# A change to a kernel

A Trainium2 kernel in raw Bass. Each change is traced through the code before it is run; then its result is given, and at the end why.

## The inputs

From the reference program:

~~~python
kernel_name = 'mk_gnn_preln_d4_gnn_r32_7f8534'
~~~

The reference program's inputs, by name, type and shape:

~~~text
x: float32 [3125, 256]
src: int32 [50000]
dst: int32 [50000]
edge_weight: float32 [50000]
L0_gnn_eps: float32 [1]
L0_gnn_W1: float32 [256, 256]
L0_gnn_b1: float32 [256]
L0_gnn_g1: float32 [256]
L0_gnn_be1: float32 [256]
L0_gnn_W2: float32 [256, 256]
L0_gnn_b2: float32 [256]
L0_gnn_g2: float32 [256]
L0_gnn_be2: float32 [256]
L1_gnn_W1: float32 [256, 256]
L1_gnn_b1: float32 [256]
L1_gnn_W2: float32 [512, 256]
L1_gnn_b2: float32 [256]
L1_gnn_Wl: float32 [512, 256]
L1_gnn_bl: float32 [256]
L1_gnn_root_idx: int32 [128]
L2_gnn_W: float32 [256, 256]
L2_gnn_b: float32 [256]
L3_gnn_W1: float32 [256, 1024]
L3_gnn_att_src1: float32 [4, 256]
L3_gnn_att_dst1: float32 [4, 256]
L3_gnn_b1: float32 [1024]
L3_gnn_gn_w: float32 [1024]
L3_gnn_gn_b: float32 [1024]
L3_gnn_gn_ms: float32 [1024]
L3_gnn_W2: float32 [1024, 256]
L3_gnn_att_src2: float32 [1, 256]
L3_gnn_att_dst2: float32 [1, 256]
L3_gnn_b2: float32 [256]
~~~

## The kernel

This version passes the check below. Parts that the changes do not touch are left out, as marked.

~~~python
from contextlib import ExitStack
import concourse.bass as bass
from concourse import mybir
ALU = mybir.AluOpType
ACT = mybir.ActivationFunctionType
F32 = mybir.dt.float32
BF16 = mybir.dt.bfloat16
# ... lines 8 to 13 stand in the diff
NB = N // Q
D = 256
KT = D // 128
E = 50000
EP = 128
# ... lines 19 to 27 left out
CT = WIDE // 128
# ... lines 29 to 40 left out
HALF = [(0, 13), (13, 12)]
COLS = [nj * Q for j0, nj in HALF]
CHUNKS = [[(0, 4 * Q), (4 * Q, 4 * Q), (8 * Q, 4 * Q), (12 * Q, Q)], [(0, 4 * Q), (4 * Q, 4 * Q), (8 * Q, 4 * Q)]]
MGROUPS = [[(0, 4), (4, 4), (8, 4), (12, 1)], [(0, 4), (4, 4), (8, 4)]]
PAIRS_OF = [[(b, min(2, nj - b)) for b in range(0, nj, 2)] for j0, nj in HALF]
# ... lines 46 to 48 left out
PB = NB // PARTS
PW = PB * Q
LCHUNKS = [(0, 3 * Q), (3 * Q, 2 * Q)]
PUNITS = [(g, part) for g in range(len(SIZES)) for part in range(PARTS)]
def slots_of(units):
    slot, width, count, prior = [], [], [], []
    at, user, uses = 0, {}, [0] * 4
    for i, (g, part) in enumerate(units):
# ... lines 57 to 67 left out
        at = (at + w) % 4
    return slot, width, count, prior, uses
SLOT, WIDTH, COUNT, PRIOR, USES = slots_of(PUNITS)
LAYERS = 6
TS = 3
CS = 3
STEPS = 2 * HEADS
LCR = 6
HCR = 6
# ... lines 77 to 86 stand in the diff
    def value(self):
        return self.n if self.iv is None else self.iv * self.per + self.n
    def mark(self, ins):
        self.n += 1
        ins.then_inc(self.sem, 1)
    def join(self, but=0):
        self.eng.wait_ge(self.sem, self.value() - but)
# ... lines 94 to 104 left out
def gnn_stack(nc, x, src, dst, edge_weight, eps0, W01, b01, g01, be01, W02, b02, g02, be02,
              W11, b11, W12, b12, Wl1, bl1, root_idx, W2, b2, W31, as31, ad31, b31, gnw, gnb, gnms,
              W32, as32, ad32, b32, out):
    with ExitStack() as ctx:
        sems = {}
        def S(name):
            if name not in sems:
                sems[name] = ctx.enter_context(nc.semaphore(name))
            return sems[name]
        def sb(name, shape, dt=F32):
            return ctx.enter_context(nc.sbuf_tensor(name, shape, dt))
        pairs = nc.dram_tensor("pairs", (TRASH + (2 * SC + 1) * 128, 2), F32, kind="Internal").ap()
        wt_d = nc.dram_tensor("wt_d", (NB, 128, N), F32, kind="Internal").ap()
        ct_d = nc.dram_tensor("ct_d", (NB, 128, N), U16, kind="Internal").ap()
        uv_d = [nc.dram_tensor(f"uv{s}_d", (HEADS + 1, 2, COLS[s]), F32, kind="Internal").ap() for s in range(2)]
        WCH = [(h0 * Q + o, w) for h, (h0, nh) in enumerate(HALF) for o, w in CHUNKS[h]]
# ... lines 121 to 135 stand in the diff
        LW = COLS[0]
        HW = LW // 2 + 1
# ... lines 138 to 142 left out
        def stage_at(i):
            s, h = divmod(SLOT[i], 2)
            w = WSTF[s][:, h * 2 * PW:(h + WIDTH[i]) * 2 * PW]
            c = CSTF[s][:, h * PW:(h + WIDTH[i]) * PW].bitcast(U16)
# ... lines 147 to 153 stand in the diff
        pjunk = PT[:, 4 * D:4 * D + 4 * Q]
        LC = [R[:, TR * LW + s * HW:TR * LW + (s + 1) * HW].bitcast(U16) for s in range(LCR)]
# ... lines 156 to 159 left out
        yT = Fb[:, N:N + YR * 4 * Q].rearrange("p (s c) -> p s c", s=YR)
        aggT = [t[:, 0:2 * LW].rearrange("p (k c) -> p k c", k=KT) for t in (Xf, Fb)]
# ... lines 162 to 168 stand in the diff
        gst = wB[:, 0:CT * NYC * 6].rearrange("p (t c s) -> p t c s", t=CT, c=NYC)
# ... lines 170 to 175 left out
        cols = sb("cols", [128, 6, KT])
# ... lines 177 to 179 left out
        ones = sb("ones", [128, 128])
# ... lines 181 to 183 left out
        node = sb("node", [128, NB])
# ... lines 185 to 190 stand in the diff
        bst = sb("bst", [128, KT, 7, 6])
        mv = sb("mv", [128, CT, 2])
        aff = sb("aff", [128, 6, CT])
# ... lines 194 to 196 left out
        iota = ag[:, :, :].rearrange("p a f -> p (a f)")[:, 0:4 * Q]
# ... lines 198 to 250 left out
        ps = ctx.enter_context(nc.psum_tensor("ps", [128, 8, 512], F32))
# ... lines 252 to 255 left out
        NE = HALF[0][1]
        CBE = [(j, min(4, NE - j)) for j in range(0, NE, 4)]
        CBL = [(j, min(4, NB - j)) for j in range(NE, NB, 4)]
        QG = [(k, j, nj) for j, nj in CBL for k in range(KT)]
        EARLY = [(j, half) for j in range(NE) for half in range(2)]
# ... lines 261 to 267 stand in the diff
        EARLY_MAX = {}
        for j in range(14, NB):
            n0 = sum(len(v) for v in EARLY_MAX.values())
# ... lines 271 to 278 left out
        def items(k):
# ... lines 280 to 284 left out
            for c in range(nc_ + 1):
                if c < nc_:
                    seq += [("mid", c, co) for co in range(KT)]
                if c:
                    seq += [("bn", b0, nb) for b0, nb in PAIRS_OF[h] if 4 * (c - 1) <= b0 < 4 * c]
# ... lines 290 to 295 stand in the diff
        PLAN[1][0] = [2]
        for k in range(LAYERS):
            at = 1 if k + 1 < 4 else 2
# ... lines 299 to 302 left out
            if k == 1:
# ... lines 304 to 312 stand in the diff
            if k == 4:
# ... lines 314 to 320 left out
        for a_, (it, k) in enumerate(AUX):
# ... lines 322 to 325 left out
        EVA = [sum(4 if i % 2 == 0 else 3 for i in range(k)) for k in range(LAYERS + 1)]
        EVD = [3 * k for k in range(LAYERS + 1)]
# ... lines 328 to 341 left out
        base, total = {}, 0
        for stage_name, groups in (("hw", len(HW_SEQ)), ("y2", KT * len(NCH)), ("l0", len(JP)),
                                   ("h5", len(QG)), ("z3", NB)):
            base[stage_name] = total
# ... lines 346 to 351 stand in the diff
            half = k % 2
# ... lines 353 to 363 left out
        DQ = [(2, 0, 2 * Q), (2, 1, 0)]
# ... lines 365 to 384 left out
        LNP = [(0, 0, NB), (1, 0, NB)] + [(l,) + HALF[h] for l in (2, 3) for h in range(2)]
        LNAT = 9
        WLOADS = 25
        def lnpart(l, half):
            return l if l < 2 else 2 * l - 2 + half
        NCHH = [(HALF[h][0] * Q + o, w) for h in range(2) for o, w in CHUNKS[h]]
        colb = sb("colb", [128, 2 * KT])
        @block.sync
        def _(sp):
# ... lines 394 to 401 left out
            def features_in():
                for p0, p1 in PART:
# ... lines 404 to 410 stand in the diff
            sp.dma_start(pairs[TRASH:TRASH + (2 * SC + 1) * 128, :].rearrange("(p c) t -> p (c t)", p=128),
                         R[:, 0:2 * (2 * SC + 1)]).then_inc(S("zero_tail"), 16)
# ... lines 413 to 464 left out
            sp.wait_ge(S("deg_done"), len(PUNITS))
# ... lines 466 to 471 stand in the diff
                if q >= TS:
                    sp.wait_ge(S("l12_pe"), q - TS + 1)
                sp.dma_start(TL[q % TS][:, 0:w], wt_d[j, :, c0:c0 + w]).then_inc(S(f"t_in{q % TS}"), 16)
                if q in SCAN_AT:
                    m = SCAN_AT[q]
                    if m >= CS:
                        sp.wait_ge(S("cn_made"), m - CS + 1)
                    count_load(m, m % NB, m // NB)
            for q in range(4 * NB, 6 * NB):
# ... lines 481 to 490 stand in the diff
            def uv_rows(n, row, half, set_):
# ... lines 492 to 504 left out
            def result_out(p, i):
                y0 = first_of(p) + 1 + len(CHUNKS[p % 2])
                if y0 <= i < y0 + 2 * len(CHUNKS[p % 2]):
# ... lines 508 to 514 stand in the diff
                sp.wait_ge(S("l3_max"), len(EARLY) + r - LCR + 1)
# ... lines 516 to 578 left out
        def _(pool):
# ... lines 580 to 651 left out
            for k in range(NMG - 2, NMG):
# ... lines 653 to 658 stand in the diff
                    pool.wait_ge(S("l3_max"), r - ES + 1)
# ... lines 660 to 704 left out
        def _(pe):
# ... lines 706 to 779 left out
# ... lines 780 to 786 stand in the diff
                if what == "turn":
# ... lines 788 to 847 left out
            def aux_item(a):
# ... lines 849 to 851 left out
                if it == "norms":
                    pe.wait_ge(S("vsq_made"), 1)
                    for f in range(KT):
                        last = mm(ps[:, 7, 0:HEADS], ones[:, :], vsq[:, f, :], start=f == 0, stop=f == KT - 1)
# ... lines 856 to 861 stand in the diff
                    if kk in (0, KT):
# ... lines 863 to 877 stand in the diff
# ... lines 878 to 907 left out
            def early_scores(g):
# ... lines 909 to 915 left out
                for j in range(j0, j0 + nj):
                    for f in range(KT):
# ... lines 918 to 923 stand in the diff
                if layer == 0:
                    pe.wait_ge(S("ln_done"), NB + j + 1)
# ... lines 926 to 948 stand in the diff
                if k == 0:
                    if j == 0:
                        pe.wait_ge(S("aux_dve"), 1)
# ... lines 952 to 956 left out
# ... lines 957 to 962 stand in the diff
# ... lines 963 to 1071 left out
            def unit(q, rows):
# ... lines 1073 to 1086 left out
                if k < DPE:
                    if j == 0 and k:
                        pe.wait_ge(S("den_out"), k)
                    nb, first, at = DQ[half]
                    for c in range(4):
                        last = mm(ps[c * 32:(c + 1) * 32, 6, at:at + nb * Q], ones[0:Q, 0:32],
# ... lines 1093 to 1098 stand in the diff
                if q < NB:
# ... lines 1100 to 1153 left out
        def _(act):
# ... lines 1155 to 1162 left out
            for t in WSTF[1:] + CSTF[1:] + [PT[:, :]]:
                a(t[96:128, :], nothing.to_broadcast([32, t.shape[1]]), ACT.Copy).then_inc(S("stage_clear"), 1)
            for r in range(FIRST_ROUNDS):
                act.wait_ge(S(f"first_two{r % LAND}"), 32 * (r // LAND + 1))
# ... lines 1167 to 1179 stand in the diff
# ... lines 1180 to 1202 left out
            for i, (g, part) in enumerate(PUNITS):
# ... lines 1204 to 1207 left out
                for b in range(PB):
# ... lines 1209 to 1211 left out
                    a(cst[0:Q, b, 0:nb * Q], ps[0:Q, 5 + 2 * (n % 2), 0:nb * Q], ACT.Copy).then_inc(S("tr_ev"), 1)
                    if b == 0 and i:
                        plane_store(i - 1)
# ... lines 1215 to 1223 stand in the diff
                          bias=aff[:, 3, c:c + 1]).then_inc(S(bn + "_done"), 1)
# ... lines 1225 to 1236 left out
            act.wait_ge(S("deg_max"), 1)
# ... lines 1238 to 1244 stand in the diff
                    if c < 3:
                        dst, src_ = aggL[:, 0, o:o + w], ps[:, bank_of(0, c)[0], 0:w]
                        if k // 2 == 1:
                            a(dst, src_, ACT.Identity, bias=colb[:, 0:1]).then_inc(S("evA"), 1)
                        else:
                            a(dst, src_, ACT.Copy).then_inc(S("evA"), 1)
                    elif k // 2 == 1:
                        for f in range(KT):
# ... lines 1253 to 1259 stand in the diff
                if k == 3:
                    normalise(2, 0, H)
            for q in range(4 * NB, 6 * NB):
# ... lines 1263 to 1283 stand in the diff
                act.wait_ge(S("l3_a"), q + 1)
# ... lines 1285 to 1341 left out
        def _(dve):
            v_ = nc.vector
            tt, ts, stt, cp = v_.tensor_tensor, v_.tensor_scalar, v_.scalar_tensor_tensor, v_.tensor_copy
            link = Chain(dve, S("dve_chain"))
            v_.memset(dst_i[EFULL:ECC, ELAST:CW], N).then_inc(S("edge_pad"), 1)
            v_.memset(src_i[EFULL:ECC, ELAST:CW], EPAD).then_inc(S("edge_pad"), 1)
# ... lines 1348 to 1354 stand in the diff
                link(ts(tmp, tmp, ROUND, None, ALU.add))
# ... lines 1356 to 1379 left out
            dve.wait_ge(S("edge_pe"), 3)
# ... lines 1381 to 1387 stand in the diff
                if c == 0:
# ... lines 1389 to 1427 left out
            for t in range(NSC):
# ... lines 1429 to 1465 left out
                    stats_of(t - STAT0)
# ... lines 1467 to 1473 stand in the diff
                    for c, (n0, nn) in enumerate(NCHH):
# ... lines 1475 to 1483 left out
            for i, (g, part) in enumerate(PUNITS):
# ... lines 1485 to 1493 left out
                for c, (o, w) in enumerate(LCHUNKS):
# ... lines 1495 to 1508 left out
                    if c == 0:
                        if seen:
                            dve.wait_ge(S("diag"), seen)
# ... lines 1512 to 1522 stand in the diff
                    for c in range(KT):
                        dve.wait_ge(S("ring_ev"), base[y] + n + 1)
                        link.mark(v_.bn_stats(bst[:, c, m, :], buf[:, c, n0:n0 + nn]))
                        n += 1
                link.join()
# ... lines 1528 to 1534 stand in the diff
            link.join()
# ... lines 1536 to 1542 stand in the diff
            bn_affine("bn1", 1, 2, aff[:, 5, 0:KT], ALU.add)
# ... lines 1544 to 1571 left out
            def aux_in(a):
# ... lines 1573 to 1576 left out
                elif it[0] == "turn":
                    nj = CBE[it[1]][1]
                    if it[2] == KT:
                        cp(FE[:, :, 0:nj * Q], ps[:, 7, 0:KT * nj * Q].rearrange("p (k n) -> p k n", k=KT))\
# ... lines 1581 to 1591 stand in the diff
                elif it == "rootr1":
                    cp(rootr[0:Q, :], ps[0:Q, 7, 0:D]).then_inc(S("aux_dve"), 1)
                    dve.wait_ge(S("aux_dve"), a + 1)
# ... lines 1595 to 1616 left out
                    dve.sem_inc(S("bn_ready"), nb)
# ... lines 1618 to 1630 left out
                else:
# ... lines 1632 to 1638 left out
                    dve.sem_inc(S("aux_dve"), 1)
# ... lines 1640 to 1646 stand in the diff
                    dst, src_ = aggL[:, 1, o:o + w], ps[:, bank_of(1, c)[0], 0:w]
                    if k // 2 == 1:
                        ts(dst, src_, colb[:, 1:2], None, ALU.add).then_inc(S("evD"), 1)
# ... lines 1650 to 1657 left out
                for c, (o, w) in enumerate(CHUNKS[k % 2]):
                    t = aggL[:, 0, o:o + w] if c < 3 else aggL[:, :, o:o + w]
                    dve.wait_ge(S("evA"), EVA[k] + c + 1)
                    stt(t, t, 0.01, t, ALU.mult, ALU.max).then_inc(S("f3A"), 1)
# ... lines 1662 to 1674 stand in the diff
                    w = min(acc.shape[1], COLS[half] - o)
                    t, c = C16[m % CS][0:Q, o:o + w], acc[0:Q, 0:w]
                    if j:
# ... lines 1678 to 1685 stand in the diff
                dve.wait_ge(S("att_in"), 32)
# ... lines 1687 to 1733 left out
            for q in range(LAYERS * NB):
# ... lines 1735 to 1738 left out
                if q == 5 * NB + 7:
# ... lines 1740 to 1750 stand in the diff
                        dve.wait_ge(S("aux_pe"), 3)
# ... lines 1752 to 1756 left out
                    if a == LAST[4]:
# ... lines 1758 to 1769 stand in the diff
                if k == 5 and j in EARLY_MAX:
# ... lines 1771 to 2014 left out
def kernel(**inputs):
# ... lines 2016 to 2021 left out
    for name in _INS:
        a = _np.ascontiguousarray(inputs[name])
        arrays["in_" + name] = a
        args.append(nc.dram_tensor("in_" + name, a.shape, _mybir.dt.from_np(a.dtype), kind="ExternalInput").ap())
    args.append(nc.dram_tensor("out_0", (N, D), F32, kind="ExternalOutput").ap())
# ... lines 2027 to 2029 left out
~~~

## The check

Each version is built for the chip and then run in the instruction-level simulator with its race detector on. The run must end, and the outputs must be finite and agree with the reference within bounds. A version can fail by a data race, a semaphore race, a deadlock, NaN or inf, wrong values, a read of memory that it has not written, or a refusal by the build. The simulator fills memory that was never written with NaN and refuses most reads of bytes that still belong to an earlier tile.

## Change 1, to the kernel above

~~~diff
--- before.py
+++ after.py
@@ -8,6 +8,7 @@
 I32 = mybir.dt.int32
 U32 = mybir.dt.uint32
 U16 = mybir.dt.uint16
+F32R = mybir.dt.float32r
 AX_X = mybir.AxisListType.X
 N = 3125
 Q = 125
@@ -77,10 +78,14 @@
 TR = 4
 YR = 6
 LATER = 2
+RANKS = 16
+EXACT = 4096.0
 LN_EPS = 1e-5
 BN_EPS = 1e-5
 ROUND = 12582912.0
 CREDIT = 2
+BN_AT = {"bn1": 1, "bn2": 2}
+ROWS_OUT = (2, 20)
 class Chain:
     def __init__(self, eng, sem):
         self.eng, self.sem, self.n, self.iv, self.per = eng, sem, 0, None, 0
@@ -121,15 +126,20 @@
         wide_d = [nc.dram_tensor(f"wide{c}_d", (128, CT, w), F32, kind="Internal").ap() for c, (o, w) in enumerate(WCH)]
         den_d = [[nc.dram_tensor(f"den{a}{h}_d", (128, COLS[h] - 8 * Q), F32, kind="Internal").ap() for h in range(2)]
                  for a in range(2)]
+        hl_d = [nc.dram_tensor(f"{t}_d", (N, D), F32, kind="Internal").ap() for t in ("high", "low")]
         x_d = nc.dram_tensor("x_d", (Q, NB * D), F32, kind="Internal").ap()
         pair_rows = pairs[0:TRASH, :].rearrange("(i p c) t -> i p c t", p=128, c=ROW)
+        def pair_sb(name, shape):
+            at = -(-nc.sbuf_base // 32) * 32
+            plain = sb(name, shape)
+            return plain, nc.alloc_sbuf_tensor_at(name + "r", shape, F32R, offset=at)
         X = sb("X", [128, NB, D])
-        H = sb("H", [128, NB, D])
-        B = sb("B", [128, NB * D])
+        H, HR = pair_sb("H", [128, NB, D])
+        B, B_r = pair_sb("B", [128, NB * D])
         Fb = sb("Fb", [128, KT * N])
-        R = sb("R", [128, 4 * N])
+        R, R_r = pair_sb("R", [128, 4 * N])
         PT = sb("PT", [128, 4 * 4 * Q])
-        Bn = B[:, :].rearrange("p (j f) -> p j f", f=D)
+        Bn, BR = [t[:, :].rearrange("p (j f) -> p j f", f=D) for t in (B, B_r)]
         F = Fb[:, :].rearrange("p (k n) -> p k n", k=KT)
         G = R[:, 0:2 * N].rearrange("p (k n) -> p k n", k=KT)
         Xf, Hf = [t[:, :, :].rearrange("p j f -> p (j f)") for t in (X, H)]
@@ -147,7 +157,14 @@
             return w.rearrange("p (b c) -> p b c", b=PB), c.rearrange("p (b c) -> p b c", b=PB)
         aggL = R[:, 0:2 * LW].rearrange("p (k c) -> p k c", k=KT)
         C16 = [R[:, 2 * LW + s * HW:2 * LW + (s + 1) * HW].bitcast(U16) for s in range(CS)]
-        TL = [R[:, 2 * N + s * LW:2 * N + (s + 1) * LW] for s in range(TS)]
+        TW_ = LW + 1
+        TL, TLr = [[t[:, 2 * N + s * TW_:2 * N + (s + 1) * TW_] for s in range(TS)] for t in (R, R_r)]
+        UPPER = R[:, 2 * N + TS * TW_:2 * N + TS * TW_ + Q]
+        Bn0 = Fb[:, 0:HALF[0][1] * D].rearrange("p (j f) -> p j f", f=D)
+        F0 = HALF[0][1] * D
+        rest_c = Fb[0:RANKS, F0 + HW:F0 + HW + N // 2 + 1].bitcast(U16)
+        rest_b = Fb[0:RANKS, F0 + HW:F0 + HW + N // 2 + 1].bitcast(BF16)
+        picked = R[0:RANKS, 2 * LW + CS * HW:2 * LW + CS * HW + 2 * D]
         f2T = Fb[:, 0:2 * LW].rearrange("p (k c) -> p k c", k=KT)
         cnp = [[(0, Fb[:, 2 * LW:3 * LW])], [(0, Fb[:, 3 * LW:KT * N]), (11 * Q, PT[:, 1600:1600 + Q])]]
         tmp = [PT[:, s * 2 * D:(s + 1) * 2 * D] for s in range(2)]
@@ -162,7 +179,10 @@
         wA = sb("wA", [128, 5 * KT * D])
         w01, w02, w11 = [wA[:, k * KT * D:(k + 1) * KT * D].rearrange("p (k n) -> p k n", k=KT) for k in range(3)]
         w12 = wA[:, 3 * KT * D:5 * KT * D].rearrange("p (k n) -> p k n", k=2 * KT)
-        wB = sb("wB", [128, 4 * KT * D])
+        wB, wBr = pair_sb("wB", [128, 4 * KT * D])
+        rest_r = wBr[0:RANKS, 2 * KT * D:3 * KT * D]
+        rest_f = rest_r.bitcast(F32)
+        rest_t = PT[0:RANKS, 4 * D:4 * D + 4 * Q]
         wl1 = wB[:, 0:2 * KT * D].rearrange("p (k n) -> p k n", k=2 * KT)
         w2, w2T = [wB[:, k * KT * D:(k + 1) * KT * D].rearrange("p (k n) -> p k n", k=KT) for k in (2, 3)]
         NYC = len(CHUNKS[0]) + len(CHUNKS[1])
@@ -185,6 +205,8 @@
         pick = sb("pick", [128, NB])
         norm = sb("norm", [128, NB])
         cnn = sb("cnn", [128, NB])
+        sel = sb("sel", [128, 12])
+        sel_u = sb("sel_u", [128, 2], U32)
         rootc = sb("rootc", [128, KT])
         rootr = sb("rootr", [128, D])
         ald = sb("ald", [128, NB, HEADS])
@@ -261,7 +283,13 @@
         LATE = [(j, half) for half in range(2) for j in range(NE, NB)]
         ES = 3
         HE = [len(EARLY[i::ES]) if i < ES else 0 for i in range(HCR)]
-        EB = [t.bitcast(U16) for t in (Fb[:, 2 * LW:2 * LW + HW], wB[:, 0:HW], R[:, TR * LW + LCR * HW:TR * LW + (LCR + 1) * HW])]
+        S1 = TR * LW + (LCR + 1) * HW
+        most = R[:, S1:S1 + 2 * NB]
+        ladder = [R[:, S1 + 2 * NB + i * (16 + NB):S1 + 2 * NB + (i + 1) * (16 + NB)] for i in range(2)]
+        S2 = S1 + 2 * NB + 2 * (16 + NB)
+        flag, rank, named, junk = [R[:, S2 + i * NB:S2 + (i + 1) * NB] for i in range(4)]
+        idp = R[:, S2 + 4 * NB:S2 + 4 * NB + RANKS]
+        EB = [t.bitcast(U16) for t in (Fb[:, F0:F0 + HW], wB[:, 0:HW], R[:, TR * LW + LCR * HW:TR * LW + (LCR + 1) * HW])]
         macc0 = [PT[:, 0:LW], wA[:, 0:COLS[1]]]
         FE = wA[:, COLS[1]:COLS[1] + KT * 4 * Q].rearrange("p (k n) -> p k n", k=KT)
         EARLY_S = {13: 0, 15: 1, 17: 2, 18: 3}
@@ -290,6 +318,7 @@
             return seq
         SCAN = 2 * NB
         SCAN_AT = {7 + n * 4 // 3: n for n in range(SCAN)}
+        DONE = [(k + 1) * NB + max(k - 3, 0) for k in range(LAYERS)]
         AUX = [("w2T", None)] + [("root1", None), ("rootr1", None)]
         PLAN = [[[] for j in range(NB)] for k in range(LAYERS + 1)]
         PLAN[0][NB - 1] = [1]
@@ -304,9 +333,9 @@
                 AUX.append(("rootr2", None))
                 PLAN[2][at].append(len(AUX) - 1)
             if k == 2:
-                for h in range(2):
-                    AUX.append((("sums", h), None))
-                    PLAN[3][at + h].append(len(AUX) - 1)
+                for n, it in enumerate(("ranks", "ids")):
+                    AUX.append((it, None))
+                    PLAN[3][9 + n].append(len(AUX) - 1)
             if k == 3:
                 AUX.append(("norms", None))
                 PLAN[4][10].append(len(AUX) - 1)
@@ -346,6 +375,8 @@
             total += groups
         def bank_of(f, c):
             return (f * 3 + c, 0) if c < 3 else (6, f * Q)
+        def cast_of(n):
+            return n + n // NB
         def ev_acts(k):
             return 4 if k % 2 == 0 else 3
         def results(k):
@@ -404,7 +435,7 @@
                     sp.dma_start(X[p0:p1, :, :], x.rearrange("(j p) f -> p j f", p=Q)[p0:p1]).then_inc(S("x_in"), 16)
                 sp.dma_start(idx_i[:, 0:1], root_idx[0:1].partition_broadcast(128)).then_inc(S("idx_in"), 16)
                 sp.dma_start(small[:, 0:1], eps0.partition_broadcast(128)).then_inc(S("idx_in"), 16)
-                sp.dma_start(w01[:, :, :], W01.rearrange("(k p) n -> p k n", p=128)).then_inc(S("w01_in"), 16)
+                sp.dma_start(w01[:, :, :], W01.rearrange("(k p) n -> p k n", p=128)).then_inc(S("idx_in"), 16)
             sp.wait_ge(S("zero_made"), 1)
             flat = pairs[0:TRASH, :].rearrange("(i p r c) t -> i p r (c t)", p=128, r=ZR, c=ROW // ZR)
             zero = R[:, 0:2 * ROW // ZR].unsqueeze(1).to_broadcast([128, ZR, 2 * ROW // ZR])
@@ -466,6 +497,12 @@
             def count_load(m, j, half):
                 c0, w = HALF[half][0] * Q, COLS[half]
                 sp.dma_start(C16[m % CS][:, 0:w], ct_d[j, :, c0:c0 + w]).then_inc(S(f"c16_in{m % CS}"), 16)
+            def rows_out(half):
+                j0, nj = HALF[half]
+                sp.wait_ge(S("bn_ready"), NB + j0 + nj)
+                for t, rows in zip(hl_d, (BR, HR)):
+                    sp.dma_start(t.rearrange("(j p) f -> p j f", p=Q)[:, j0:j0 + nj, :], rows[0:Q, j0:j0 + nj, :].bitcast(F32))\
+                        .then_inc(S("hl_out"), 16)
             for q in range(4 * NB):
                 k, j = divmod(q, NB)
                 c0, w = HALF[k % 2][0] * Q, COLS[k % 2]
@@ -481,10 +518,12 @@
                 k, j = divmod(q, NB)
                 n = q - 4 * NB
                 if n >= CS:
-                    sp.wait_ge(S("cast"), n - CS + 1)
+                    sp.wait_ge(S("cast"), cast_of(n - CS) + 1)
                 else:
                     sp.wait_ge(S("cn_made"), SCAN)
                 count_load(SCAN + n, j, k % 2)
+                if n in ROWS_OUT:
+                    rows_out(ROWS_OUT.index(n))
             def lc_load(r, j, half):
                 sp.dma_start(LC[r % LCR][:, 0:COLS[half]], ct_d[j, :, HALF[half][0] * Q:HALF[half][0] * Q + COLS[half]])\
                     .then_inc(S(f"lc_in{r % LCR}"), 16)
@@ -508,7 +547,7 @@
                     y_store(p, (i - y0) // KT, (i - y0) % KT)
                 if p < STEPS - 2 and i == first_of(p) - 1:
                     uv_rows(p + 2, p // 2 + 1, p % 2, 0)
-            sp.wait_ge(S("l12_pe"), 6 * NB)
+            sp.wait_ge(S("l12_pe"), DONE[5])
             for r in range(LCR):
                 lc_load(r, *LATE[r])
             for r in range(LCR, len(LATE)):
@@ -653,6 +692,20 @@
                 first_two(k)
                 last_two(k)
                 pool.sem_inc(S("rounds_done"), 1)
+            pool.wait_ge(S("t_in0"), 16)
+            for s in range(TS):
+                g.memset(TLr[s][:, LW:TW_].bitcast(F32), 0.0).then_inc(S("pool_consts"), 1)
+            link(g.memset(UPPER, 1.0))
+            g.affine_select(out=UPPER, in_=UPPER, compare_op=ALU.is_gt, fill=0.0, base=0, pattern=[[1, Q]],
+                            channel_multiplier=-1).then_inc(S("pool_consts"), 1)
+            pool.wait_ge(S("rest_made"), 2)
+            pool.wait_ge(S("l12_pe"), 4 * NB)
+            by_place, by_node = [bass.IndirectOffsetOnAxis(ap=sel_u[0:RANKS, i:i + 1], axis=0) for i in range(2)]
+            pool.indirect_dma_start(rest_c[:, 0:N], None, ct_d.rearrange("b p n -> (b p) n"), by_place)\
+                .then_inc(S("picked"), 16)
+            pool.wait_ge(S("hl_out"), 64)
+            for i in range(2):
+                pool.indirect_dma_start(picked[:, i * D:(i + 1) * D], None, hl_d[i], by_node).then_inc(S("picked"), 16)
             pool.wait_ge(S("aux_pe"), LAST[3] + 1)
             for r, (j, half) in enumerate(EARLY):
                 if r >= ES:
@@ -780,7 +833,7 @@
             pe.wait_ge(S("merged"), NSC)
             pe.wait_ge(S("ln_done"), 1 * NB)
             pe.wait_ge(S("eps_made"), 1)
-            pe.wait_ge(S("w01_in"), 16)
+            pe.wait_ge(S("idx_in"), 48)
             for n, (what, g, x_) in enumerate(HW_SEQ):
                 j, nj = CB[g]
                 ring_wait("hw", n)
@@ -856,6 +909,12 @@
                     for f in range(CT):
                         last = mm(ps[:, 7, HEADS:HEADS + 1], ones[:, :], vsb[:, f:f + 1], start=f == 0, stop=f == CT - 1,
                                   skip_group_check=True)
+                elif it == "ranks":
+                    pe.wait_ge(S("pool_consts"), 8 + TS)
+                    pe.wait_ge(S("rest_made"), 1)
+                    last = mm(ps[0:Q, 7, 0:1], UPPER[0:Q, :], ladder[1][0:Q, 15 + NB:16 + NB], start=True, stop=True)
+                elif it == "ids":
+                    last = mm(ps[0:RANKS, 7, 0:1], idp[0:Q, :], ones[0:Q, 0:1], start=True, stop=True)
                 elif it[0] == "turn":
                     g, kk = it[1], it[2]
                     j0, nj = CBE[g]
@@ -863,15 +922,8 @@
                         pe.wait_ge(S("ln_done"), 3 * NB + j0 + nj)
                     for n, f in enumerate(range(KT) if kk == KT else [kk]):
                         for m in range(nj):
-                            last = tr(ps[:, 7, (n * nj + m) * Q:(n * nj + m + 1) * Q], Bn[0:Q, j0 + m, f * 128:(f + 1) * 128],
+                            last = tr(ps[:, 7, (n * nj + m) * Q:(n * nj + m + 1) * Q], Bn0[0:Q, j0 + m, f * 128:(f + 1) * 128],
                                       ident[0:Q, 0:Q])
-                elif it[0] == "sums":
-                    pe.wait_ge(S("cn_made"), (it[1] + 1) * NB)
-                    for o, acc in cnp[it[1]]:
-                        for b in range(min(acc.shape[1], COLS[it[1]] - o) // Q):
-                            at = o // Q + b
-                            last = mm(ps[0:Q, 7, at:at + 1], acc[0:Q, b * Q:(b + 1) * Q], ones[0:Q, 0:1],
-                                      start=True, stop=True, skip_group_check=True)
                 elif it == "rootr1" or it == "rootr2":
                     pe.wait_ge(S("rootb"), 1 if it == "rootr1" else 2)
                     w = w12 if it == "rootr1" else wl1
@@ -918,6 +970,42 @@
                         last = mm(ps[0:Q, 6, j * 2 * HEADS:(j + 1) * 2 * HEADS], FE[:, f, (j - j0) * Q:(j - j0 + 1) * Q],
                                   va[:, f, :], start=f == 0, stop=f == KT - 1, skip_group_check=True)
                 last.then_inc(S("ald_mm"), 1)
+            def bank_free(k, f, c):
+                bank = bank_of(f, c)[0]
+                if bank == 6 or f == 0:
+                    pe.wait_ge(S("evA"), EVA[k - 1] + (c + 1 if bank < 6 else ev_acts(k - 1)))
+                else:
+                    pe.wait_ge(S("evD"), EVD[k - 1] + c + 1)
+                if bank == 6 and k == 4:
+                    pe.wait_ge(S("cn_made"), SCAN + 1)
+            def source_sums(j):
+                if j == 3:
+                    pe.wait_ge(S("cn_made"), SCAN)
+                    pe.wait_ge(S("evA"), EVA[3])
+                for b in range(max(2 * j - 6, 0), min(2 * j - 4, NB)):
+                    half = int(b >= HALF[1][0])
+                    at = (b - HALF[half][0]) * Q
+                    o, acc = [(o, acc) for o, acc in cnp[half] if o <= at][-1]
+                    mm(ps[0:Q, 6, 2 * D - 32 + b:2 * D - 31 + b], acc[0:Q, at - o:at - o + Q], ones[0:Q, 0:1],
+                       start=False, stop=True, skip_group_check=True)
+            def count_unit(k, j, u, pair, jj, rows):
+                pe.wait_ge(S("cast"), u - 4 * NB + 1)
+                for f in range(KT):
+                    for i, part in enumerate(pair):
+                        for c, (o, w) in enumerate(CHUNKS[k % 2]):
+                            bank, at = bank_of(f, c)
+                            if c == 3:
+                                at, w = f * (Q + 1), Q + 1
+                            if j == 0 and i == 0:
+                                bank_free(k, f, c)
+                            last = mm(ps[:, bank, at:at + w], part[0:rows, jj, f * 128:(f + 1) * 128],
+                                      TLr[u % TS][0:rows, o:o + w], start=j == 0 and i == 0 and at == 0,
+                                      stop=j == NB and i == 1, skip_group_check=c == 3)
+                last.then_inc(S("l12_pe"), 1)
+            def rest_unit(k):
+                pe.wait_ge(S("rest_made"), 3)
+                kept = [rest_r[:, i * D:(i + 1) * D].unsqueeze(1) for i in range(2)]
+                count_unit(k, NB, DONE[k] - 1, kept, 0, RANKS)
             def step_unit(q):
                 k, j = divmod(q, NB)
                 layer, half = divmod(k, 2)
@@ -926,23 +1014,18 @@
                 elif layer == 1:
                     pe.wait_ge(S("bn_ready"), j + 1)
                 else:
-                    pe.wait_ge(S("ln_done"), 2 * NB + j + 1)
-                if layer < 2:
-                    pe.wait_ge(S(f"t_in{q % TS}"), 16 * (q // TS + 1))
-                else:
-                    pe.wait_ge(S("cast"), q - 4 * NB + 1)
-                    j0, nj = HALF[half]
-                    if j0 <= j < j0 + nj:
-                        pe.wait_ge(S("minus"), j + 1)
+                    pe.wait_ge(S("bn_ready"), NB + j + 1)
+                    count_unit(k, j, 4 * NB + cast_of(q - 4 * NB), (BR, HR), j, Q)
+                    return
+                pe.wait_ge(S(f"t_in{q % TS}"), 16 * (q // TS + 1))
+                if k == 3:
+                    source_sums(j)
                 rows = Bn if layer == 1 else H
                 for f in range(KT):
                     for c, (o, w) in enumerate(CHUNKS[half]):
                         bank, at = bank_of(f, c)
                         if j == 0 and k:
-                            if bank == 6 or f == 0:
-                                pe.wait_ge(S("evA"), EVA[k - 1] + (c + 1 if bank < 6 else ev_acts(k - 1)))
-                            else:
-                                pe.wait_ge(S("evD"), EVD[k - 1] + c + 1)
+                            bank_free(k, f, c)
                         last = mm(ps[:, bank, at:at + w], rows[0:Q, j, f * 128:(f + 1) * 128], TL[q % TS][0:Q, o:o + w],
                                   start=j == 0 and at == 0, stop=j == NB - 1, skip_group_check=c == 3)
                 last.then_inc(S("l12_pe"), 1)
@@ -957,6 +1040,8 @@
             for q in range(LAYERS * NB):
                 step_unit(q)
                 k, j = divmod(q, NB)
+                if k >= 4 and j == NB - 1:
+                    rest_unit(k)
                 if k == 5 and j in EARLY_S:
                     early_scores(EARLY_S[j])
                 for a in PLAN[k][j]:
@@ -1093,6 +1178,7 @@
                                   TT[q % TR][0:Q, c * nb * Q:(c + 1) * nb * Q],
                                   start=j == 0 and first == 1, stop=j == NB - 1, skip_group_check=True)
                 last.then_inc(S("l3_pe"), 1)
+            pe.wait_ge(S("ln_done"), 4 * NB + HALF[0][1])
             prelude_first(0, "l3_max", len(EARLY) + len(LATE) // 2, 0, macc0)
             for q in range(STEPS * NB):
                 unit(q, Bn)
@@ -1167,13 +1253,18 @@
                 act.sem_inc(S("early_ok"), 1)
                 act.wait_ge(S(f"last_two{r % LAND}"), 32 * (r // LAND + 1))
                 act.sem_inc(S("early_ok"), 1)
-            def normalise(l, half, dst):
+            def spread(l, half):
                 p = lnpart(l, half)
                 act.wait_ge(S("ln_var"), p + 1)
                 j0, nj = LNP[p][1:]
                 a(lns[0:Q, 4, j0:j0 + nj], lns[0:Q, 3, j0:j0 + nj], ACT.Sqrt).then_inc(S("ln_std"), 1)
                 act.wait_ge(S("ln_aff"), p + 1)
-                for j in range(j0, j0 + nj):
+            def normalise(l, half, dst):
+                spread(l, half)
+                j0, nj = LNP[lnpart(l, half)][1:]
+                normal_rows(dst, j0, j0 + nj)
+            def normal_rows(dst, j0, j1):
+                for j in range(j0, j1):
                     a(dst[0:Q, j, :], X[0:Q, j, :], ACT.Relu,
                       scale=lns[0:Q, 4, j:j + 1], bias=lns[0:Q, 5, j:j + 1]).then_inc(S("ln_done"), 1)
             normalise(0, 0, H)
@@ -1215,9 +1306,9 @@
             plane_store(len(PUNITS) - 1)
             act.wait_ge(S("deg_done"), len(PUNITS))
             def normalise_features(bn, src_, buf):
-                act.wait_ge(S(bn + "_var"), 1)
-                a(aff[:, 1, 0:KT], aff[:, 0, 0:KT], ACT.Sqrt).then_inc(S(bn + "_std"), 1)
-                act.wait_ge(S(bn + "_aff"), 1)
+                act.wait_ge(S("bn_var"), BN_AT[bn])
+                a(aff[:, 1, 0:KT], aff[:, 0, 0:KT], ACT.Sqrt).then_inc(S("bn_std"), 1)
+                act.wait_ge(S("bn_aff"), BN_AT[bn])
                 for n0, nn in NCH:
                     for c in range(KT):
                         a(buf[:, c, n0:n0 + nn], src_[:, c, n0:n0 + nn], ACT.Relu, scale=aff[:, 2, c:c + 1],
@@ -1238,7 +1329,7 @@
             a(norm[0:Q, :], norm[0:Q, :], ACT.Sqrt).then_inc(S("deg_std"), 1)
             normalise(1, 0, H)
             def evac_f0(k):
-                act.wait_ge(S("l12_pe"), (k + 1) * NB)
+                act.wait_ge(S("l12_pe"), DONE[k])
                 if k:
                     act.wait_ge(S("aux_pe"), LAST[k - 1] + 1)
                 for c, (o, w) in enumerate(CHUNKS[k % 2]):
@@ -1253,7 +1344,8 @@
                             last = a(aggL[:, f, o:o + w], ps[:, 6, f * Q:(f + 1) * Q], ACT.Identity, bias=colb[:, f:f + 1])
                         last.then_inc(S("evA"), 1)
                     else:
-                        a(aggL[:, :, o:o + w], ps[:, 6, 0:KT * Q].rearrange("p (k q) -> p k q", k=KT), ACT.Copy)\
+                        e = Q + k // 4
+                        a(aggL[:, :, o:o + w], ps[:, 6, 0:KT * e].rearrange("p (k q) -> p k q", k=KT)[:, :, 0:Q], ACT.Copy)\
                             .then_inc(S("evA"), 1)
             for k in range(1, 4):
                 evac_f0(k - 1)
@@ -1263,21 +1355,36 @@
                 n = q - 4 * NB
                 k, j = divmod(q, NB)
                 w = COLS[k % 2]
-                m = SCAN + n
+                u, m = 4 * NB + cast_of(n), SCAN + n
+                j0, nj = HALF[k % 2]
                 act.wait_ge(S(f"c16_in{m % CS}"), 16 * (m // CS + 1))
-                act.wait_ge(S("l12_pe"), q - TS + 1)
-                a(TL[q % TS][0:Q, 0:w], C16[m % CS][0:Q, 0:w], ACT.Copy).then_inc(S("cast"), 1)
+                if j0 <= j < j0 + nj:
+                    act.wait_ge(S("minus"), j + 1)
+                act.wait_ge(S("l12_pe"), u - TS + 1)
+                a(TLr[u % TS][0:Q, 0:w], C16[m % CS][0:Q, 0:w], ACT.Copy).then_inc(S("cast"), 1)
                 if j == 2:
                     evac_f0(k - 1)
                 if n == LNAT:
-                    normalise(2, 1, H)
+                    spread(2, 1)
+                if LNAT <= n < LNAT + 4:
+                    j0 = HALF[1][0] + 3 * (n - LNAT)
+                    normal_rows(H, j0, j0 + 3)
+                if j == NB - 1:
+                    act.wait_ge(S("rest_made"), 3)
+                    act.wait_ge(S("l12_pe"), u + 1 - TS + 1)
+                    c0 = HALF[k % 2][0] * Q
+                    a(TLr[(u + 1) % TS][0:RANKS, 0:w], rest_b[:, c0:c0 + w], ACT.Copy).then_inc(S("cast"), 1)
                 if n == NB + 5:
                     act.wait_ge(S("aux_dve"), NORMS + 1)
                     a(kb[:, 1, 0:HEADS], kb[:, 0, 0:HEADS], ACT.Sqrt).then_inc(S("norms_sqrt"), 1)
                 if n == NB + LNAT + 1:
-                    normalise(3, 0, Bn)
+                    spread(3, 0)
+                if NB + LNAT < n <= NB + LNAT + len(CBE):
+                    j0, nj = CBE[n - NB - LNAT - 1]
+                    normal_rows(Bn0, j0, j0 + nj)
             evac_f0(5)
             normalise(3, 1, Bn)
+            normal_rows(Bn, 0, NE)
             def exp_unit(q):
                 k, j = divmod(q, NB)
                 w = COLS[k % 2]
@@ -1348,7 +1455,7 @@
             v_.memset(wgt_c[EFULL:ECC, ELAST:CW], 0.0).then_inc(S("edge_pad"), 1)
             v_.memset(R[:, 0:2 * ROW // ZR], 0.0).then_inc(S("zero_made"), 1)
             link.mark(v_.memset(later[:, :, :], 0.0))
-            v_.memset(ones[:, :], 1.0).then_inc(S("ones_made"), 1)
+            link.mark(v_.memset(ones[:, :], 1.0))
             def block_of(out_, in_i, tmp):
                 link(cp(out_, in_i))
                 link(ts(tmp, out_, 1.0 / Q, 0.5 / Q - 0.5, ALU.mult, ALU.add))
@@ -1381,7 +1488,7 @@
             ts(bneed[0:1, :], ps[0:1, 7, 0:ECC], 1.0, None, ALU.add).then_inc(S("need_made"), 1)
             dve.wait_ge(S("pool_consts"), 7)
             link.mark(cp(bminf[0:1, :], ps[0:1, 7, ECC:2 * ECC]))
-            dve.wait_ge(S("ones_made"), 1)
+            link.join()
             dve.wait_ge(S("stage_clear"), 1)
             def same(t, c):
                 k = key[:, t * SC + c:t * SC + c + 1]
@@ -1467,7 +1574,7 @@
                 if t == STAT0 + NB:
                     ln_scale(0, 0)
                 if t == STAT0 + 2 + NB:
-                    dve.wait_ge(S("idx_in"), 32)
+                    dve.wait_ge(S("idx_in"), 48)
                     link(cp(small[:, 4:5], idx_i[:, 0:1]))
                     link.mark(ts(small[:, 5:6], small[:, 0:1], 1.0, None, ALU.add))
                     ts(pick[:, :], node[:, :], small[:, 4:5], None, ALU.is_equal).then_inc(S("pick_made"), 1)
@@ -1512,11 +1619,11 @@
                         v_.tensor_reduce(out=degp[0:Q, part, j0:j0 + nb], in_=rows[0:Q, 0:nb, :, 1],
                                          axis=AX_X, op=ALU.add).then_inc(S("deg_done"), 1)
             def bn_affine(bn, g_, be, centre, op):
-                dve.wait_ge(S(bn + "_std"), 1)
+                dve.wait_ge(S("bn_std"), BN_AT[bn])
                 link(v_.reciprocal(aff[:, 1, 0:KT], aff[:, 1, 0:KT]))
                 link(tt(aff[:, 2, 0:KT], aff[:, 1, 0:KT], cols[:, g_, :], ALU.mult))
                 link(tt(aff[:, 4, 0:KT], aff[:, 2, 0:KT], centre, ALU.mult))
-                tt(aff[:, 3, 0:KT], cols[:, be, :], aff[:, 4, 0:KT], op).then_inc(S(bn + "_aff"), 1)
+                tt(aff[:, 3, 0:KT], cols[:, be, :], aff[:, 4, 0:KT], op).then_inc(S("bn_aff"), 1)
             def bn_stats(y, bn, buf, g_, be):
                 n = 0
                 for m, (n0, nn) in enumerate(NCH):
@@ -1528,7 +1635,7 @@
                 for c in range(KT):
                     link.mark(v_.bn_aggr(mv[:, c, :], bst[:, c, :, :].rearrange("p m s -> p (m s)")))
                 link.join()
-                ts(aff[:, 0, 0:KT], mv[:, 0:KT, 1], BN_EPS, None, ALU.add).then_inc(S(bn + "_var"), 1)
+                ts(aff[:, 0, 0:KT], mv[:, 0:KT, 1], BN_EPS, None, ALU.add).then_inc(S("bn_var"), 1)
                 bn_affine(bn, g_, be, mv[:, 0:KT, 0], ALU.subtract)
             dve.wait_ge(S("l0_ev"), NL0)
             sum_stats(*last_sum)
@@ -1536,7 +1643,7 @@
             for c in range(KT):
                 link.mark(v_.bn_aggr(mv[:, c, :], bst1[:, c, :, :].rearrange("p m s -> p (m s)")))
             link.join()
-            ts(aff[:, 0, 0:KT], mv[:, 0:KT, 1], BN_EPS, None, ALU.add).then_inc(S("bn1_var"), 1)
+            ts(aff[:, 0, 0:KT], mv[:, 0:KT, 1], BN_EPS, None, ALU.add).then_inc(S("bn_var"), 1)
             dve.wait_ge(S("w_in"), 16 * WLOADS)
             link(tt(aff[:, 5, 0:KT], mv[:, 0:KT, 0], cols[:, 0, :], ALU.add))
             link(tt(aff[:, 5, 0:KT], cols[:, 0, :], aff[:, 5, 0:KT], ALU.subtract))
@@ -1581,11 +1688,10 @@
                             .then_inc(S("aux_dve"), 1)
                     else:
                         cp(FE[:, it[2], 0:nj * Q], ps[:, 7, 0:nj * Q]).then_inc(S("aux_dve"), 1)
-                elif it[0] == "sums":
-                    j0, nj = HALF[it[1]]
-                    link(tt(cnn[0:Q, j0:j0 + nj], ps[0:Q, 7, 0:nj], norm[0:Q, j0:j0 + nj], ALU.subtract))
-                    link(tt(cnn[0:Q, j0:j0 + nj], cnn[0:Q, j0:j0 + nj], norm[0:Q, j0:j0 + nj], ALU.mult))
-                    dve.sem_inc(S("aux_dve"), 1)
+                elif it == "ranks":
+                    rank_rows()
+                elif it == "ids":
+                    rank_ids()
                 elif it == "root1":
                     root_row(ps[:, 7, 0:KT], True)
                     dve.sem_inc(S("aux_dve"), 1)
@@ -1640,7 +1746,7 @@
                     for m in range(nb):
                         stats_of(j0 + m)
             def evac_f1(k):
-                dve.wait_ge(S("l12_pe"), (k + 1) * NB)
+                dve.wait_ge(S("l12_pe"), DONE[k])
                 if k:
                     dve.wait_ge(S("aux_pe"), LAST[k - 1] + 1)
                 for c, (o, w) in enumerate(CHUNKS[k % 2][0:3]):
@@ -1662,13 +1768,16 @@
             def own_counts(q):
                 k, j = divmod(q, NB)
                 j0, nj = HALF[k % 2]
+                m = SCAN + q - 4 * NB
                 if j0 <= j < j0 + nj:
-                    dve.wait_ge(S("cast"), q - 4 * NB + 1)
-                    dg = TL[q % TS][0:Q, (j - j0) * Q:(j - j0 + 1) * Q]
+                    dve.wait_ge(S(f"c16_in{m % CS}"), 16 * (m // CS + 1))
+                    dg = C16[m % CS][0:Q, (j - j0) * Q:(j - j0 + 1) * Q]
                     tt(dg, dg, ident[0:Q, 0:Q], ALU.subtract).then_inc(S("minus"), 1)
             def scan_tile(m):
                 half, j = divmod(m, NB)
+                w = COLS[half]
                 dve.wait_ge(S(f"c16_in{m % CS}"), 16 * (m // CS + 1))
+                link.mark(v_.tensor_reduce(out=most[0:Q, m:m + 1], in_=C16[m % CS][0:Q, 0:w], axis=AX_X, op=ALU.max))
                 if j:
                     dve.wait_ge(S("cn_made"), m)
                 for o, acc in cnp[half]:
@@ -1678,8 +1787,68 @@
                         last = stt(c, t, norm[0:Q, j:j + 1], c, ALU.mult, ALU.add)
                     else:
                         last = ts(c, t, norm[0:Q, j:j + 1], None, ALU.mult)
+                link.join()
                 last.then_inc(S("cn_made"), 1)
+            def heavy_flags():
+                dve.wait_ge(S("t_in0"), 16)
+                for t in ladder:
+                    link.mark(v_.memset(t[0:Q, 0:16], 0.0))
+                link.mark(ts(named[0:Q, :], node[0:Q, :], 1.0, None, ALU.add))
+                link(tt(flag[0:Q, :], most[0:Q, 0:NB], most[0:Q, NB:2 * NB], ALU.max))
+                link(ts(flag[0:Q, :], flag[0:Q, :], EXACT, None, ALU.is_gt))
+                link(cp(ladder[0][0:Q, 16:], flag[0:Q, :]))
+                for i, by in enumerate((1, 2, 4, 8, 16)):
+                    t = ladder[i % 2][0:Q, :]
+                    link(tt(ladder[1 - i % 2][0:Q, 16:], t[:, 16:], t[:, 16 - by:16 + NB - by], ALU.add))
+                dve.sem_inc(S("rest_made"), 1)
+            def rank_rows():
+                link(stt(rank[0:Q, :], ladder[1][0:Q, 16:], ps[0:Q, 7, 0:1], flag[0:Q, :], ALU.add, ALU.mult))
+                for r in range(RANKS):
+                    link(stt(junk[0:Q, :], rank[0:Q, :], r + 1.0, named[0:Q, :], ALU.is_equal, ALU.mult,
+                             accum_out=idp[0:Q, r:r + 1]))
+                dve.sem_inc(S("aux_dve"), 1)
+            def rank_ids():
+                c = [sel[0:RANKS, i:i + 1] for i in range(5)]
+                link.mark(ts(c[0], ps[0:RANKS, 7, 0:1], 0.5, None, ALU.is_ge))
+                link(ts(c[1], ps[0:RANKS, 7, 0:1], 1.0, 0.0, ALU.subtract, ALU.max))
+                dve.sem_inc(S("aux_dve"), 1)
+                link(ts(c[2], c[1], 1.0 / Q, 0.5 / Q - 0.5, ALU.mult, ALU.add))
+                link(ts(c[2], c[2], ROUND, None, ALU.add))
+                link(ts(c[2], c[2], ROUND, None, ALU.subtract))
+                link.mark(stt(sel_u[0:RANKS, 0:1], c[2], 128.0 - Q, c[1], ALU.mult, ALU.add))
+                link.mark(cp(sel_u[0:RANKS, 1:2], c[1]))
+                for g, (n0, nn) in enumerate(NCHH):
+                    link.mark(ts(sel[0:RANKS, 5 + g:6 + g], c[1], float(n0), None, ALU.subtract))
+                link.join()
+                dve.sem_inc(S("rest_made"), 1)
+            def rest_counts(g):
+                n0, w = NCHH[g]
+                dve.wait_ge(S("picked"), 16)
+                c, t = rest_c[:, n0:n0 + w], rest_t[:, 0:w]
+                link(stt(t, iota[0:RANKS, 0:w], sel[0:RANKS, 5 + g:6 + g], c, ALU.is_equal, ALU.subtract))
+                link(cp(rest_r[:, 0:w], t))
+                link(tt(rest_b[:, n0:n0 + w], rest_f[:, 0:w], t, ALU.subtract))
+            def rest_rows():
+                dve.wait_ge(S("picked"), 48)
+                link(ts(rest_r, picked, sel[0:RANKS, 0:1], None, ALU.mult))
+                dve.sem_inc(S("rest_made"), 1)
+            def split_rows(half, n):
+                b0, nb = PAIRS_OF[half][n]
+                j0 = HALF[half][0] + b0
+                dve.wait_ge(S("l12_pe"), 3 * NB + HALF[0][1] if half == 0 else 4 * NB)
+                dve.wait_ge(S("ln_done"), 2 * NB + j0 + nb)
+                rows = H[0:Q, j0:j0 + nb, :]
+                link(cp(BR[0:Q, j0:j0 + nb, :], rows))
+                link(tt(HR[0:Q, j0:j0 + nb, :], rows, BR[0:Q, j0:j0 + nb, :].bitcast(F32), ALU.subtract))
+                dve.sem_inc(S("bn_ready"), nb)
+            def sums_in():
+                dve.wait_ge(S("l12_pe"), 3 * NB + 16)
+                link(tt(cnn[0:Q, :], ps[0:Q, 6, 2 * D - 32:2 * D - 32 + NB], norm[0:Q, :], ALU.subtract))
+                tt(cnn[0:Q, :], cnn[0:Q, :], norm[0:Q, :], ALU.mult).then_inc(S("cn_made"), 1)
             def add_bias(j):
+                if j == 0:
+                    dve.wait_ge(S("cn_made"), SCAN + 1)
+                dve.wait_ge(S("ln_done"), 2 * NB + HALF[0][1] if j < HALF[0][1] else 3 * NB)
                 link.mark(stt(X[0:Q, j, :], bcs[0:Q, 3, :], cnn[0:Q, j:j + 1], X[0:Q, j, :], ALU.mult, ALU.add))
             def attention_columns():
                 dve.wait_ge(S("w31_in"), 16)
@@ -1740,11 +1909,11 @@
                     norm_factors()
                 if k and j == (2 if k >= 4 else 0):
                     evac_f1(k - 1)
-                if q + 1 >= 4 * NB and q + 1 < LAYERS * NB:
-                    own_counts(q + 1)
+                if 4 * NB <= q + 2 < LAYERS * NB:
+                    own_counts(q + 2)
                 for a in PLAN[k][j]:
                     aux_in(a)
-                    if AUX[a][0] == "norms" or AUX[a][0][0] in ("turn", "sums"):
+                    if AUX[a][0] in ("norms", "ranks", "ids") or AUX[a][0][0] == "turn":
                         continue
                     if a == LAST[1]:
                         link(v_.tensor_reduce(out=small[:, 28:30], in_=rootp[:, :, :], axis=AX_X, op=ALU.add))
@@ -1758,12 +1927,20 @@
                         ln_scale(3, 0)
                 if q in SCAN_AT:
                     scan_tile(SCAN_AT[q])
-                if k == 3 and j >= NB - HALF[0][1]:
-                    dve.wait_ge(S("ln_done"), 2 * NB + HALF[0][1])
-                    add_bias(j - (NB - HALF[0][1]))
-                if k == 4 and j >= NB - HALF[1][1]:
-                    dve.wait_ge(S("ln_done"), 3 * NB)
-                    add_bias(HALF[1][0] + j - (NB - HALF[1][1]))
+                if q == 3 * NB:
+                    heavy_flags()
+                if k == 3 and HALF[0][1] <= j < HALF[0][1] + len(PAIRS_OF[0]):
+                    split_rows(0, j - HALF[0][1])
+                if k == 3 and j == NB - 3:
+                    sums_in()
+                if k == 4:
+                    if 10 <= j < 10 + len(PAIRS_OF[1]):
+                        split_rows(1, j - 10)
+                    add_bias(j)
+                    if 16 <= j < 16 + len(NCHH):
+                        rest_counts(j - 16)
+                    if j == NB - 1:
+                        rest_rows()
                 if k == 5 and j in EARLY_S:
                     score_scales(*CBE[EARLY_S[j]], EARLY_S[j] + 1)
                     dve.sem_inc(S("asc_made"), 1)
~~~

### Trace

1. The hunks, in order.
   - Header: adds `F32R`, `RANKS=16`, `EXACT`, `BN_AT`, `ROWS_OUT=(2,20)`.
   - Buffers: `pair_sb` aliases H, B, R, wB as float32r. `TL` gets stride LW+1. `UPPER`, `rest_c/rest_b`, `picked`, `Bn0`, `rest_r`, `rest_t`, `sel`, `sel_u`, `most`, `ladder`, `idp` are new, and `EB[0]` moves.
   - Plan: `sums` items become `ranks` and `ids`; `DONE` and `cast_of` are added.
   - SP: `w01_in` joins `idx_in`; `rows_out` writes `hl_d` with `hl_out`.
   - Pool: pad memsets, `UPPER`, and three gathers on `picked`.
   - PE: `source_sums` in bank 6, `count_unit`, `rest_unit`.
   - ACT: casts to `TLr`, `spread`/`normal_rows`, a rest cast.
   - DVE: own counts in C16, row maxima, flags, ranks, `rest_counts`, `rest_rows`, `split_rows`, `sums_in`, and `add_bias` moved.
   - Semaphores: bn names merged; `ones_made` replaced by the chain.

2. R layout. LW=1625, HW=13*125//2+1=813. C16 occupies 3250..5689, `picked` 5689..6201. TL starts at 6250 and ends at 6250+3*1626=11128; UPPER ends at 11253. EB[2] is 11378..12191. `most` starts at 12191, the ladders end at 12323, four rows of 25 end at 12423, and idp ends at 12439, below 12500. No overlap while these live.

3. Fb layout. F0=3328, EB[0] is 3328..4141 and rest_c 4141..5704, which overlaps the cnp accumulators from 3250 to 6250. Does the gather overwrite live sums? `source_sums` reads blocks at j=3..15 of k=3, and the pool waits `l12_pe` >= 4*NB=100 first. That wait closes it, for EB[0] too, since the early loads follow on the pool queue.

4. Bank 6. `source_sums` uses `start=False` at columns 480..504. The k=2 group cleared the bank's bits at its first matmul and wrote only columns 0..249, so these columns have clear bits and overwrite, as the Trainium skill's PSUM page gives it. k=3 has three chunks and does not touch bank 6. `sums_in` waits 3*NB+16=91, so unit j=15 has ended. k=4 waits `cn_made` SCAN+1 before reusing the bank.

5. float32r widths. Chunks are 500 wide, the last padded from 125 to 126. f=0 lands at column 0 and f=1 at 126; evacuation uses e=126 and keeps 0:125. The moving slice 1500..1626 reads pad column 1625. The pool zeroes it, and PE waits `pool_consts` 8+TS=11 at k=3 j=9: 7 older increments, three memsets, one select. Written before read.

6. Unit counts. DONE[4]=126 and DONE[5]=152. k=4 uses u=100..124, the rest unit is 125, and k=5 starts at 126 since cast_of(25)=26. The rest unit waits `cast` 26, ACT's 26th. The SP wait at n=25 is cast_of(22)+1=23. Counts agree.

7. Own counts. At q=98 the DVE waits for c16 tile m=50, loaded after `cn_made` 50. Scans end at q=7+65=72, so this is available. ACT waits `minus` j+1 before casting; k=4 reaches 13, and k=5 starts with 14 at j=13. SP reloads a slot only after its cast.

8. Deadlock around the splits. DVE at k=4 j=10 waits ln_done 50+15=65. ACT emits rows 13..15 at n=9, giving 66. At j=15 it needs 75, given by ACT n=12, whose `minus` 13 is issued at DVE j=10 before the split. PE needs split rows only from j=13. `rows_out(0)` at n=2 needs bn_ready 38, made in k=3. No cycle appears. `split_rows(0)` overwrites B rows 0..12 only after l12_pe 88, the end of the k=3 reads of those rows.

9. The rest chain. `rest_counts` forms -(c'), rounds it into rest_r, and writes the remainder over rest_c as bf16 in place, each link waited. The ct_d row is node+3*block, matching 128-row blocks. `rest_rows` later overwrites the rest_r scratch and increments `rest_made` to 3, which ACT and PE await.

10. The gathers' semaphore. Pool issues the ct_d gather with `.then_inc(S("picked"), 16)`, then `pool.wait_ge(S("hl_out"), 64)`, then two more gathers incrementing the same `picked`. DVE's `rest_counts` waits `picked` >= 16 at k=4 j=16. Is the 16 certain to be the first gather's? Only if that gather has finished, or the DVE wait has passed, before the second is issued.

11. Follow hl_out to 64. `rows_out(1)` runs at SP n=20 and needs bn_ready 50, given by DVE at j=15, before its j=16 wait. The count load n=20 needs cast 18, hence ACT n=17, which needs l12_pe 115, PE unit j=14; casts past j=12 need no `minus`. None of this needs DVE past j=16 or the first gather's completion. Pool itself never waits on `picked`. So gathers two and three can be in flight with the first still incomplete.

12. The Trainium skill's DMA page says that two DMAs in flight sharing one semaphore can fill each other's count, and that order on one queue does not order completion. Thus `picked` >= 16 may be met by a mixture, and rest_c read before it lands. Elsewhere, `idx_in` was raised from 32 to 48 when a third DMA joined, and slot semaphores reissue only after consumption; here neither holds. The final wait of 48 covers all three and is sound.

13. `heavy_flags` waits `t_in0` >= 16: later loads in slot 0 follow PE's wait on the first, so only the first can satisfy it. `hl_out` is waited at its full total of 64.

14. Weighing: layouts, PSUM bits, counts and cycles close. The one opening is the partial wait on `picked`, where increments of later gathers are unordered with the DVE wait. In usual timing the data would be right, but a detector working on ordering should report it. The forecast is a semaphore race, with a pass as the alternative if the checker treats one queue's DMAs as ordered.

Verdict before the run: it fails with a semaphore race (chance of passing: 42 in 100).

### Result

The version failed with a semaphore race.

~~~text
SemaphoreRace: Pool (I-6396) increments semaphore 192:picked from 16 to 32 and is not ordered after DVE (I-22483)'s wait for it >= 16, which can be met by Pool (I-6392) (incremented it to 16) and also by this update: on hardware the wait may pass after either.
~~~

## Trying a fix

Steps 10 to 12 found this: I-6396 is the second gather, I-22483 the DVE wait in `rest_counts`, I-6392 the first gather. The raise from 16 to 32 can be ordered after the first completion; a Pool wait supplies that without another semaphore.

~~~diff
--- before.py
+++ after.py
@@ -705,4 +705,5 @@
                 .then_inc(S("picked"), 16)
             pool.wait_ge(S("hl_out"), 64)
+            pool.wait_ge(S("picked"), 16)
             for i in range(2):
                 pool.indirect_dma_start(picked[:, i * D:(i + 1) * D], None, hl_d[i], by_node).then_inc(S("picked"), 16)
~~~

Before Pool issues a row gather, only the `ct_d` gather can have raised `picked`, so 16 then means its data has landed. The later raises come after the one that DVE counts, and 48 still needs all three. The wait adds no cycle, because the first gather needs nothing from Pool's later code. A race or wrong value elsewhere in this large change, hidden until now, is the remaining risk; a pass is more likely. Chance of passing: 75 in 100.

The patched version passed the check.

The pass confirms that Pool's wait for 16 before the row gathers orders their increments after the first one, which is all that DVE's wait needed. It cures the fault and keeps every part of the change. Ordering the raise after DVE's wait would have met the rule as well, so the first completion was not the only thing that it could follow. It gives up the overlap of the first gather with the two later ones. The patched version was not run on a chip.

## Why change 1 failed

The deciding rule is that an increment which a wait does not count is safe if it comes after that wait, or after the increments that the wait counted. The Trainium skill's DMA page gives the ground: DMAs in flight on one semaphore can fill each other's count. The only wait between the first gather and the row gathers was the one for `hl_out`, and that needs neither the first gather's completion nor DVE's wait. A chip could read part of `rest_c` stale.

The trace in hindsight. The forecast was right, and for the right cause: steps 10 to 12 decided it, and they hold. The result settles the doubt in step 14: the checker does not take the semaphore increments of DMAs issued on one Pool queue as ordered. Step 12's statement that the final wait of 48 is sound fits the patched version, which leaves that wait as it is.

To carry over. When a change adds several DMAs on one semaphore, check each wait below the full total: the next DMA must be issued only after that wait has passed or the earlier DMA has completed. Follow what the issuing engine waits for between them.
